# A change to a kernel

A Trainium2 kernel in Tile for eight cores. Each change is traced through the code before it is run; then its result is given, and at the end why.

## The inputs

From the reference program:

~~~python
kernel_name = 'mk_seq_postln_d1_jaxref_r4_318cc2'
_drawn_inputs = setup_float32
def setup_float32(seed: int=0):
    np.random.seed(seed)
    _w = jnp.asarray
    def _L0_attn_setup():
        import jax, jax.numpy as jnp
        import numpy as np
        key = jax.random.key(0)
        ks = jax.random.split(key, 5)
        B, S, D = (1, 1024, 512)
        H, Dh = (16, 128)
        scale = 1.0 / np.sqrt(D).astype(np.float32)
        return {'x': jax.random.normal(ks[0], (B, S, D), dtype=jnp.float32), 'W_K': jax.random.normal(ks[1], (H, Dh, D), dtype=jnp.float32) * scale, 'W_Q': jax.random.normal(ks[2], (H, Dh, D), dtype=jnp.float32) * scale, 'W_V': jax.random.normal(ks[3], (H, Dh, D), dtype=jnp.float32) * scale, 'W_O': jax.random.normal(ks[4], (D, H * Dh), dtype=jnp.float32) * scale}
    _L0_attn_in = _L0_attn_setup()
    def _L0_ffn_setup():
        import jax, jax.numpy as jnp
        import numpy as np
        B, T = (1, 128)
        DIM = 512
        MOE_INTER = 352
        N_EXPERTS = 64
        TOPK = 6
        N_SHARED = 2
        SHARED_INTER = N_SHARED * MOE_INTER
        CAPACITY = 128
        ROUTE_SCALE = 1.0
        key = jax.random.key(0)
        ks = jax.random.split(key, 8)
        def w(k, shape, fan_in):
            return jax.random.normal(k, shape, jnp.float32) * fan_in ** (-0.5)
        return {'x': jax.random.normal(ks[0], (B, T, DIM), jnp.float32), 'gate_w': w(ks[1], (N_EXPERTS, DIM), DIM), 'w1': w(ks[2], (N_EXPERTS, MOE_INTER, DIM), DIM), 'w2': w(ks[3], (N_EXPERTS, DIM, MOE_INTER), MOE_INTER), 'w3': w(ks[4], (N_EXPERTS, MOE_INTER, DIM), DIM), 'sw1': w(ks[5], (SHARED_INTER, DIM), DIM), 'sw2': w(ks[6], (DIM, SHARED_INTER), SHARED_INTER), 'sw3': w(ks[7], (SHARED_INTER, DIM), DIM)}
    _L0_ffn_in = _L0_ffn_setup()
    _d = {'L0_attn_x': _L0_attn_in['x'], 'L0_attn_W_K': _L0_attn_in['W_K'], 'L0_attn_W_Q': _L0_attn_in['W_Q'], 'L0_attn_W_V': _L0_attn_in['W_V'], 'L0_attn_W_O': _L0_attn_in['W_O'], 'L0_ffn_gate_w': _L0_ffn_in['gate_w'], 'L0_ffn_w1': _L0_ffn_in['w1'], 'L0_ffn_w2': _L0_ffn_in['w2'], 'L0_ffn_w3': _L0_ffn_in['w3'], 'L0_ffn_sw1': _L0_ffn_in['sw1'], 'L0_ffn_sw2': _L0_ffn_in['sw2'], 'L0_ffn_sw3': _L0_ffn_in['sw3']}
    _x0 = _d['L0_attn_x']
    _d['L0_attn_x'] = jax.random.normal(jax.random.fold_in(jax.random.key(0), 1), (1, 2048, 512), dtype=_x0.dtype)
    del _x0
    return _d
def setup_float32(seed=0):
    import zlib
    import numpy as np
    out = dict(_drawn_inputs(seed))
    spreads = {}
    factors = {}
    for name, (base, spread) in spreads.items():
        noise = np.random.default_rng([zlib.crc32(name.encode()), seed]).standard_normal(out[name].shape)
        drawn = base * np.exp(spread * noise) if base else spread * noise
        out[name] = jnp.asarray(drawn.astype(out[name].dtype))
    for name, factor in factors.items():
        out[name] = (out[name] * factor).astype(out[name].dtype)
    return out
def setup_inputs():
    return {k: jnp.asarray(v).astype(jnp.bfloat16) for k, v in setup_float32(0).items()}
~~~

## The kernel

This version passes the check below. Parts that the changes do not touch are left out, as marked.

~~~python
import concourse.bass as bass
import concourse.tile as tile
from concourse import mybir
from concourse.kernels.custom_comms.operand import get_peer_info
from concourse.libnrt import ArmIdentity, PhysicalAddress, logical_to_physical_core_id
AX = ("core_a", "core_b", "hbm")
BF = mybir.dt.bfloat16
F32 = mybir.dt.float32
I32 = mybir.dt.int32
U32 = mybir.dt.uint32
ACT = mybir.ActivationFunctionType
OP = mybir.AluOpType
AXX = mybir.AxisListType.X
ET = mybir.EngineType
SAFE_LO, SAFE_HI = 1e-20, 1e30
RG = [list(range(8))]
def input_shard_spec():
    return {
        "L0_attn_W_K": (AX, None, None),
        "L0_attn_W_Q": (AX, None, None),
        "L0_attn_W_V": (AX, None, None),
        "L0_attn_W_O": (None, AX),
# ... lines 23 to 28 left out
    }
def root_routes():
    routes, incs = {}, {}
    for k in range(128):
        arm = ArmIdentity(k, n=128)
        rank = arm.logical % 8
        root = logical_to_physical_core_id(arm.logical - rank)
        peer = get_peer_info(arm.pa, PhysicalAddress.from_phys(root))
        routes[k] = (rank, peer)
        if rank:
            incs[root] = incs.get(root, 0) + bin(peer.peer_dma_mask).count("1")
    return routes, incs
def kernel(tc, ins, outs):
    nc = tc.nc
# ... lines 43 to 45 left out
    WK, WQ, WV, WO = (ins["L0_attn_W_" + s] for s in "KQVO")
# ... lines 47 to 52 left out
    with ExitStack() as st:
        cst = st.enter_context(tc.tile_pool(name="cst", bufs=1))
        ps_b = st.enter_context(tc.tile_pool(name="ps_b", bufs=4, space=bass.MemoryType.PSUM))
        ps_z = st.enter_context(tc.tile_pool(name="ps_z", bufs=4, space=bass.MemoryType.PSUM))
        dr = st.enter_context(tc.tile_pool(name="dr", bufs=1, space=bass.MemoryType.DRAM))
        wk = st.enter_context(tc.tile_pool(name="wk", bufs=1))
        wn = st.enter_context(tc.tile_pool(name="wn", bufs=3))
        pp = st.enter_context(tc.tile_pool(name="pp", bufs=4))
        ident = cst.tile([128, 128], BF, name="ident")
        nc.gpsimd.memset(ident[:], 1.0)
        nc.gpsimd.affine_select(out=ident[:], in_=ident[:], compare_op=OP.is_equal, fill=0.0, base=0,
                                pattern=[[-1, 128]], channel_multiplier=1)
        evac_n = [0]
        def evac(o, i):
            evac_n[0] += 1
            if evac_n[0] % 2:
                nc.vector.tensor_copy(o, i)
            else:
                nc.scalar.copy(o, i)
        wq_ns = []
        for j, W in enumerate((WQ, WK, WV)):
            wq_ns.append(wn.tile([128, 2, 512], BF, name="wq_n%d" % j, tag="a1"))
            (nc.scalar if j % 2 == 0 else nc.sync).dma_start(out=wq_ns[j][:], in_=W.rearrange("h p d -> p h d"))
        x_sbs = [cst.tile([128, 8, 512], BF, name="x_sb%d" % i, tag="big%d" % i) for i in range(2)]
        for j in range(8):
            (nc.scalar if j % 2 else nc.sync).dma_start(out=x_sbs[j // 4][:, 2 * (j % 4):2 * (j % 4) + 2, :],
                              in_=x[256 * j:256 * (j + 1), :].rearrange("(t p) d -> p t d", p=128))
        wo_n = wn.tile([128, 4, 256], BF, name="wo_n", tag="a3")
        nc.scalar.dma_start(out=wo_n[:], in_=WO.rearrange("(a p) f -> p a f", p=128))
        s1_n = wn.tile([88, 2, 512], BF, name="s1_n", tag="a3")
        nc.scalar.dma_start(out=s1_n[:, 0, :], in_=SW1[:, :])
        nc.scalar.dma_start(out=s1_n[:, 1, :], in_=SW3[:, :])
        s2_n = wn.tile([128, 4, 88], BF, name="s2_n", tag="a2")
        nc.scalar.dma_start(out=s2_n[:], in_=SW2.rearrange("(a p) f -> p a f", p=128))
        gw_n = wn.tile([64, 512], BF, name="gw_n", tag="a2")
        nc.scalar.dma_start(out=gw_n[:], in_=GW[:, :])
        x_own = cst.tile([128, 2, 512], BF, name="x_own", tag="x_own")
        for c in range(2):
            nc.sync.dma_start(out=x_own[:, c, :], in_=x[bass.ds(pid * 128 + c * 1024, 128), :])
        Xd = dr.tile([2048, 512], BF, name="Xd")
        Pd = dr.tile([2176, 512], BF, name="Pd")
        triu = cst.tile([128, 128], BF, name="triu")
# ... lines 95 to 97 left out
        mhalf = cst.tile([128, 1], F32, name="mhalf")
        nc.gpsimd.memset(mhalf[:], -0.5)
        onef = cst.tile([128, 1], F32, name="onef")
        nc.gpsimd.memset(onef[:], 1.0)
        ones = cst.tile([128, 128], BF, name="ones")
        nc.gpsimd.memset(ones[:], 1.0)
        io16 = cst.tile([128, 16], F32, name="io16")
        nc.gpsimd.iota(io16[:], pattern=[[1, 16]], base=0, channel_multiplier=0, allow_small_or_imprecise_dtypes=True)
        tok2 = cst.tile([128, 2], F32, name="tok2")
        nc.gpsimd.iota(tok2[:], pattern=[[1, 2]], base=0, channel_multiplier=2, allow_small_or_imprecise_dtypes=True)
        qpos = cst.tile([128, 16], F32, name="qpos")
        nc.gpsimd.iota(qpos[:], pattern=[[128, 16]], base=0, channel_multiplier=1, allow_small_or_imprecise_dtypes=True)
        t256 = cst.tile([128, 8, 64], BF, name="t256")
        nc.gpsimd.iota(t256[:], pattern=[[256, 8], [0, 64]], base=0, channel_multiplier=0, allow_small_or_imprecise_dtypes=True)
        dump = cst.tile([128, 1], F32, name="dump")
        nc.gpsimd.iota(dump[:], pattern=[[0, 1]], base=2048, channel_multiplier=1, allow_small_or_imprecise_dtypes=True)
        bd = cst.tile([128, 8, 8], F32, name="bd")
# ... lines 115 to 119 left out
        hm = cst.tile([128, 16], F32, name="hm")
# ... lines 121 to 124 left out
        wT = cst.tile([128, 3, 4, 256], BF, name="wT")
        for j in range(3):
            t = ps_b.tile([128, 4, 256], BF, name="tr", tag="b")
            for h in range(2):
                for dk in range(4):
                    nc.tensor.transpose(t[:, dk, h * 128:(h + 1) * 128], wq_ns[j][:, h, dk * 128:(dk + 1) * 128], ident[:])
            evac(wT[:, j, :, :], t[:])
        xTs = [cst.tile([128, 4, 1024], BF, name="xT%d" % i, tag="big%d" % (2 + i)) for i in range(2)]
        def xpose(tt):
            t = ps_b.tile([128, 4, 256], BF, name="tr", tag="b")
            for a in range(2):
                for dk in range(4):
                    nc.tensor.transpose(t[:, dk, a * 128:(a + 1) * 128], x_sbs[tt // 4][:, 2 * (tt % 4) + a, dk * 128:(dk + 1) * 128], ident[:])
            evac(xTs[tt // 4][:, :, (tt % 4) * 256:(tt % 4 + 1) * 256], t[:])
        qT = cst.tile([128, 2, 2048], BF, name="qT", tag="big5")
        kT = cst.tile([128, 2, 2048], BF, name="kT", tag="big6")
        v1 = cst.tile([128, 16, 2, 129], BF, name="v1", tag="big7")
        nc.vector.memset(v1[:, :, :, 128:129], 1.0)
        def qkv(g):
            for j, dst in ((0, qT), (1, kT)):
                for h in range(2):
                    m = ps_b.tile([128, 512], F32, name="mm", tag="b")
                    for dk in range(4):
                        nc.tensor.matmul(m[:], lhsT=wT[:, j, dk, h * 128:(h + 1) * 128],
                                         rhs=xTs[g // 2][:, dk, (g % 2) * 512:(g % 2 + 1) * 512], start=dk == 0, stop=dk == 3)
                    evac(dst[:, h, g * 512:(g + 1) * 512], m[:])
            for tp in range(2):
                m = ps_b.tile([128, 2, 256], F32, name="mm", tag="b")
                for a in range(2):
                    t = g * 4 + tp * 2 + a
                    for dk in range(4):
                        nc.tensor.matmul(m[:, a, :], lhsT=xTs[t // 8][:, dk, (t % 8) * 128:(t % 8 + 1) * 128], rhs=wT[:, 2, dk, :],
                                         start=dk == 0, stop=dk == 3)
                t0 = g * 4 + tp * 2
                evac(v1[:, t0:t0 + 2, :, 0:128], m[:].rearrange("p a (h e) -> p a h e", h=2))
        SC = 1.0 / float(128.0) ** 0.5
        zTs = [cst.tile([128, 8, 2, 128], BF, name="zT%d" % c, tag="zT%d" % c) for c in range(2)]
        rsums = [cst.tile([128, 2, 8], F32, name="rsum%d" % c) for c in range(2)]
        flags = {}
        def guard_flag(c):
            ok = wk.tile([128, 2, 16], F32, name="ok")
            okc = wk.tile([128, 1], F32, name="okc")
            rs = rsums[c][:].rearrange("p h t -> p (h t)")
            nc.vector.tensor_scalar(ok[:, 0, :], rs, SAFE_LO, None, op0=OP.is_ge)
            nc.vector.scalar_tensor_tensor(ok[:, 1, :], rs, SAFE_HI, ok[:, 0, :], op0=OP.is_le, op1=OP.mult, accum_out=okc[:])
            m = ps_b.tile([128, 512], F32, name="mm", tag="b")
            nc.tensor.matmul(m[0:1, 0:1], lhsT=okc[:], rhs=onef[:], start=True, stop=True)
            flags[c] = cst.tile([1, 1], I32, name="cnt%d" % c)
            nc.vector.tensor_copy(flags[c][:], m[0:1, 0:1])
        def guard(c):
            v = nc.values_load(flags[c][:], min_val=0, max_val=2048)
            with tc.If(v < 2048):
                for h in range(2):
                    with tc.For_i(0, 8, 1) as qt:
                        safe_attn(c, h, qt)
        def safe_attn(c, h, qt):
            nch = 2 * c + 2
            mx = wk.tile([128, 4], F32, name="mx")
            nb = wk.tile([128, 1], F32, name="nb")
            thr = wk.tile([128, 1], F32, name="thr")
            nc.vector.tensor_copy(thr[:], qpos[:, bass.ds(qt + c * 8, 1)])
            rm = wk.tile([128, 2, 512], F32, name="rm", tag="zr")
            r, mk = rm[:, 0, :], rm[:, 1, :]
            def scores(j):
                s = ps_b.tile([128, 512], F32, name="s", tag="b")
                nc.tensor.matmul(s[:], lhsT=qT[:, h, bass.ds(qt * 128 + c * 1024, 128)], rhs=kT[:, h, j * 512:(j + 1) * 512],
                                 start=True, stop=True)
                nc.gpsimd.iota(mk, pattern=[[1, 512]], base=j * 512, channel_multiplier=0, allow_small_or_imprecise_dtypes=True)
                nc.vector.tensor_scalar(mk, mk, thr[:], -3e38, op0=OP.is_gt, op1=OP.mult)
                nc.vector.tensor_tensor(r, s[:], mk, op=OP.add)
# ... lines 195 to 198 left out
            z = ps_z.tile([128, 2, 256], F32, name="z", tag="z")
            for j in range(nch):
                scores(j)
                nc.vector.tensor_scalar(r, r, nb[:], None, op0=OP.subtract)
                P = pp.tile([128, 512], BF, name="P")
                nc.scalar.activation(P[:], r, ACT.Exp, scale=SC)
                t = ps_b.tile([128, 4, 128], BF, name="tr", tag="b")
                for a in range(4):
                    nc.tensor.transpose(t[:, a, :], P[:, a * 128:(a + 1) * 128], ident[:])
                PT = pp.tile([128, 512], BF, name="P")
                nc.vector.tensor_copy(PT[:], t[:].rearrange("p a q -> p (a q)"))
                for a in range(4):
                    k = 4 * j + a
                    nc.tensor.matmul(z[:, 0, 0:129], lhsT=PT[:, a * 128:(a + 1) * 128], rhs=v1[:, k, h, :],
                                     start=k == 0, stop=k == 4 * nch - 1)
            nc.vector.reciprocal(nb[:], z[:, 0, 128:129])
            zn = pp.tile([128, 512], BF, name="P")
            nc.vector.tensor_scalar(zn[:, 0:128], z[:, 0, 0:128], nb[:], None, op0=OP.mult)
            t = ps_b.tile([128, 4, 128], BF, name="tr", tag="b")
            nc.tensor.transpose(t[:, 0, :], zn[:, 0:128], ident[:])
            nc.vector.tensor_copy(zTs[c][:, bass.ds(qt, 1), h, :], t[:, 0:1, :])
        def attn(g, h):
            c = g // 2
            zz = [ps_z.tile([128, 2, 256], F32, name="z", tag="z") for _ in range(2)]
            kts = list(range(4 * g, 4 * g + 4)) + list(range(4 * g))
            for kt in kts:
                off = max(0, kt - 4 * g) * 128
                s = ps_b.tile([128, 512], F32, name="s", tag="b")
                nc.tensor.matmul(s[:, off:512], lhsT=kT[:, h, kt * 128:(kt + 1) * 128],
                                 rhs=qT[:, h, g * 512 + off:(g + 1) * 512], start=True, stop=True)
                P = pp.tile([128, 512], BF, name="P")
                nc.scalar.activation(P[:, off:512], s[:, off:512], ACT.Exp, scale=SC)
                if kt >= 4 * g:
                    nc.gpsimd.affine_select(out=P[:, off:off + 128], in_=P[:, off:off + 128], compare_op=OP.is_ge,
                                            fill=0.0, base=0, pattern=[[1, 128]], channel_multiplier=-1)
                for qt in range(off // 128, 4):
                    last = kts[-1] if g > 0 else 4 * g + qt
                    nc.tensor.matmul(zz[qt // 2][:, qt % 2, 0:129], lhsT=P[:, qt * 128:(qt + 1) * 128], rhs=v1[:, kt, h, :],
                                     start=kt == 4 * g and qt % 2 == 0, stop=kt == last, skip_group_check=True)
            zn = wk.tile([128, 4, 128], BF, name="zn", bufs=2)
            for i in range(2):
                rec = wk.tile([128, 2], F32, name="rec", bufs=2)
                rs = rsums[c][:, h, (g % 2) * 4 + 2 * i:(g % 2) * 4 + 2 * i + 2]
                nc.vector.tensor_copy(rs, zz[i][:, :, 128])
                nc.vector.reciprocal(rec[:], rs)
                nc.vector.tensor_tensor(zn[:, 2 * i:2 * i + 2, :], zz[i][:, :, 0:128],
                                        rec[:].unsqueeze(2).to_broadcast([128, 2, 128]), op=OP.mult)
            t = ps_b.tile([128, 4, 128], BF, name="tr", tag="b")
            for qt in range(4):
                nc.tensor.transpose(t[:, qt, :], zn[:, qt, :], ident[:])
            r0 = (g % 2) * 4
            nc.vector.tensor_copy(zTs[c][:, r0:r0 + 4, h, :], t[:])
        for tt in range(4):
            xpose(tt)
        for g in range(2):
            qkv(g)
        pk = cst.tile([128, 2240], BF, name="pk", tag="pk")
        nc.gpsimd.memset(pk[:, 1728:2240], 0.0)
        for a2 in range(1):
            t = ps_b.tile([128, 2, 512], BF, name="tr", tag="b")
            for h in range(2):
                for a in range(4):
                    nc.tensor.transpose(t[:, h, a * 128:(a + 1) * 128], wo_n[:, a, h * 128:(h + 1) * 128], ident[:])
            evac(pk[:, 0:1024].rearrange("p (h d) -> p h d", h=2), t[:])
            t = ps_b.tile([128, 2, 4, 88], BF, name="tr", tag="b")
            for w in range(2):
                for dk in range(4):
                    nc.tensor.transpose(t[:, w, dk, :], s1_n[:, w, dk * 128:(dk + 1) * 128], ident[0:88, 0:88])
            evac(pk[:, 1024:1728].rearrange("p (w k i) -> p w k i", w=2, k=4), t[:])
            t = ps_b.tile([128, 512], BF, name="tr", tag="b")
            for a in range(4):
                nc.tensor.transpose(t[0:88, a * 128:(a + 1) * 128], s2_n[:, a, :], ident[:])
            evac(pk[0:88, 1728:2240], t[0:88, :])
        wpk = cst.tile([128, 8, 2240], BF, name="wpk", tag="wpk")
        with tc.collective(replica_groups=RG, shared_outs=[wpk[:]], sems=1, stream="w") as cc:
            inc = cc.remote_dma_broadcast_einops(wpk[:], pk[:], remote_sem=cc.sems[0], repeat="R p f -> S p R f")
            cc.wait_inc(cc.sems[0], inc, acquire=[wpk[:]])
        gwT = cst.tile([128, 4, 64], BF, name="gwT")
        t = ps_b.tile([128, 4, 64], BF, name="tr", tag="b")
        for dk in range(4):
            nc.tensor.transpose(t[:, dk, :], gw_n[:, dk * 128:(dk + 1) * 128], ident[0:64, 0:64])
        evac(gwT[:], t[:])
        x1 = cst.tile([128, 2, 512], F32, name="x1", tag="pk")
        x1T = cst.tile([128, 4, 2, 128], BF, name="x1T")
        ABs = []
        Ms = []
        def layernorm(dst, src, tag):
            stt = wk.tile([128, 6], F32, name="st")
            nc.vector.bn_stats(stt[:], src)
            mv = wk.tile([128, 2], F32, name="mv")
            nc.vector.bn_aggr(mv[:], stt[:])
            rs = wk.tile([128, 1], F32, name="rs")
            nc.vector.tensor_scalar(rs[:], mv[:, 1:2], 1e-5, None, op0=OP.add)
            nc.gpsimd.tensor_tensor(rs[:], rs[:], mhalf[:], op=OP.pow)
            nc.vector.tensor_scalar(dst, src, mv[:, 0:1], rs[:], op0=OP.subtract, op1=OP.mult)
        zrs = {}
        def send_z(c):
            zr = zrs[c] = wk.tile([128, 8, 2, 128], BF, name="zr")
            with tc.collective(replica_groups=RG, shared_outs=[zr[:]], sems=1, stream="z%d" % c) as cc:
                inc = cc.remote_dma_broadcast_einops(
                    zr[:].rearrange("p r h t -> p r (h t)"), zTs[c][:].rearrange("p s h t -> p s (h t)"),
                    remote_sem=cc.sems[0], rearrange="R p S f -> S p R f")
                cc.wait_inc(cc.sems[0], inc, acquire=[zr[:]])
        xbs = {}
        def oproj(c):
            zr = zrs[c]
            m = ps_b.tile([128, 512], F32, name="mm", tag="b")
            for s in range(8):
                for h in range(2):
                    nc.tensor.matmul(m[:], lhsT=zr[:, s, h, :], rhs=wpk[:, s, h * 512:(h + 1) * 512],
                                     start=s == 0 and h == 0, stop=s == 7 and h == 1)
            r = wk.tile([128, 512], F32, name="res")
            nc.vector.tensor_tensor(r[:], m[:], x_own[:, c, :], op=OP.add)
            layernorm(x1[:, c, :], r[:], "a%d" % c)
            xb = xbs[c] = wk.tile([128, 512], BF, name="xb")
            nc.vector.tensor_copy(xb[:], x1[:, c, :])
            with tc.collective(replica_groups=RG, shared_outs=[Xd[:]], sems=1, stream="x%d" % c) as cc:
                inc = cc.remote_dma_broadcast_einops(
                    Xd[:].rearrange("(r p c) f -> p r c f", p=128, c=2)[:, :, c, :], xb[:],
                    remote_sem=cc.sems[0], repeat="R p f -> S p R f", exact_deps=True)
                cc.wait_inc(cc.sems[0], inc, acquire=[Xd[:]])
        Ges = {}
        def router(c):
            xb = xbs[c]
            t = ps_b.tile([128, 4, 128], BF, name="tr", tag="b")
            for dk in range(4):
                nc.tensor.transpose(t[:, dk, :], xb[:, dk * 128:(dk + 1) * 128], ident[:])
            nc.scalar.copy(x1T[:, :, c, :], t[:])
            m = ps_b.tile([128, 512], F32, name="mm", tag="b")
            for dk in range(4):
                nc.tensor.matmul(m[:, 0:64], lhsT=x1T[:, dk, c, :], rhs=gwT[:, dk, :], start=dk == 0, stop=dk == 3)
            lg = wk.tile([128, 64], F32, name="lg")
            nc.vector.tensor_copy(lg[:], m[:, 0:64])
            t8 = wk.tile([128, 8], F32, name="t8")
            nc.vector.max(t8[:], lg[:])
            nm = wk.tile([128, 1], F32, name="nm")
            nc.vector.tensor_scalar(nm[:], t8[:, 0:1], -1.0, None, op0=OP.mult)
            ex = wk.tile([128, 64], F32, name="ex")
            sm = wk.tile([128, 1], F32, name="sm")
            nc.scalar.activation(ex[:], lg[:], ACT.Exp, bias=nm[:], accum_out=sm[:])
            rc = wk.tile([128, 1], F32, name="rc")
            nc.vector.reciprocal(rc[:], sm[:])
            nc.vector.tensor_scalar(ex[:], ex[:], rc[:], 1e-30, op0=OP.mult, op1=OP.max)
            G = wk.tile([128, 64], BF, name="G")
            nc.vector.scalar_tensor_tensor(G[:], lg[:], t8[:, 5:6], ex[:], op0=OP.is_ge, op1=OP.mult)
            m = ps_b.tile([128, 512], BF, name="tr", tag="b")
            nc.tensor.transpose(m[0:64, 0:128], G[:], ident[:])
            GT = wk.tile([64, 128], BF, name="GT")
            nc.vector.tensor_copy(GT[:], m[0:64, 0:128])
            Ge = Ges[c] = wk.tile([8, 8, 128], BF, name="Ge")
            with tc.collective(replica_groups=RG, shared_outs=[Ge[:]], sems=1, stream="g%d" % c) as cc:
                inc = cc.remote_dma_broadcast_einops(Ge[:], GT[:], remote_sem=cc.sems[0],
                                                     rearrange="R (S e) t -> S e R t")
                cc.wait_inc(cc.sems[0], inc, acquire=[Ge[:]])
        def slots(c):
            Ge = Ges[c]
            m = ps_b.tile([128, 512], BF, name="tr", tag="b")
            for T in range(8):
                nc.tensor.transpose(m[:, T * 8:(T + 1) * 8], Ge[:, T, :], ident[0:8, 0:8])
            M = cst.tile([128, 64], BF, name="M%d" % c)
            nc.vector.tensor_scalar(M[:], m[:, 0:64], 0.0, None, op0=OP.is_gt)
            Gt = wk.tile([128, 64], F32, name="Gt")
            nc.scalar.copy(Gt[:], m[:, 0:64])
            Ms.append(M)
            m = ps_b.tile([128, 512], F32, name="mm", tag="b")
            first = True
            if c == 1:
                for T in range(8):
                    nc.tensor.matmul(m[:, 0:64], lhsT=ones[:], start=first, stop=False, skip_group_check=True,
                                     rhs=Ms[0][:, T * 8:(T + 1) * 8].unsqueeze(1).to_broadcast([128, 8, 8]))
                    first = False
            nc.tensor.matmul(m[:, 0:64], lhsT=triu[:], rhs=M[:], start=first, stop=False, skip_group_check=True)
            for T in range(7):
                k = 7 - T
                nc.tensor.matmul(m[:, (T + 1) * 8:64], lhsT=ones[:], start=False, stop=T == 6, skip_group_check=True,
                                 rhs=M[:, T * 8:(T + 1) * 8].unsqueeze(1).to_broadcast([128, k, 8]))
            pf = wk.tile([128, 64], F32, name="pf")
            nc.vector.tensor_scalar(pf[:], M[:], -4096.0, 4095.0, op0=OP.mult, op1=OP.add)
            pi = wk.tile([128, 64], I32, name="pi")
            nc.vector.tensor_tensor(pi[:], pf[:], m[:, 0:64], op=OP.add)
            hi = wk.tile([128, 64], I32, name="hi")
            lo = wk.tile([128, 64], I32, name="lo")
            nc.vector.tensor_scalar(lo[:], pi[:], 7, None, op0=OP.bitwise_and)
            nc.vector.tensor_scalar(hi[:], pi[:], 3, None, op0=OP.arith_shift_right)
            B = wk.tile([128, 8, 4, 64], BF, name="B%d" % c, bufs=1)
            B0 = B[:, :, 0, :].rearrange("p t (e l) -> p t e l", e=8)
            nc.vector.tensor_tensor(B0, lo[:].rearrange("p (t e) -> p t e", t=8).unsqueeze(3).to_broadcast([128, 8, 8, 8]),
                                    io16[:, 0:8].unsqueeze(1).unsqueeze(1).to_broadcast([128, 8, 8, 8]), op=OP.is_equal)
            A = wk.tile([128, 64, 16], BF, name="A%d" % c, bufs=1)
            nc.vector.tensor_tensor(A[:], hi[:].unsqueeze(2).to_broadcast([128, 64, 16]),
                                    io16[:].unsqueeze(1).to_broadcast([128, 64, 16]), op=OP.is_equal)
            nc.vector.tensor_scalar(B[:, :, 1, :], B[:, :, 0, :], tok2[:, c:c + 1], None, op0=OP.mult)
            nc.vector.tensor_tensor(B[:, :, 2, :], B[:, :, 0, :], t256[:], op=OP.mult)
            nc.vector.tensor_tensor(B[:, :, 3, :].rearrange("p t (e l) -> p t e l", e=8), B0,
                                    Gt[:].rearrange("p (t e) -> p t e", t=8).unsqueeze(3).to_broadcast([128, 8, 8, 8]), op=OP.mult)
            ABs.append((A, B))
        zero = wk.tile([128, 512], BF, name="xg", bufs=8)
        nc.gpsimd.memset(zero[:], 0.0)
        nc.sync.dma_start(out=Pd[:].rearrange("(a p) f -> p a f", p=128),
                          in_=zero[:].unsqueeze(1).to_broadcast([128, 17, 512]))
        w13T, w2T = {}, {}
        def wexp(e):
            a1 = wn.tile([128, 2, 2, 512], BF, name="a1")
            a3 = wn.tile([96, 2, 512], BF, name="a3")
            a2 = wn.tile([128, 4, 352], BF, name="a2")
            for w, W in enumerate((W1, W3)):
                nc.sync.dma_start(out=a1[:, w, :, :], in_=W[e, 0:256, :].rearrange("(a p) d -> p a d", p=128))
                nc.sync.dma_start(out=a3[:, w, :], in_=W[e, 256:352, :])
            nc.sync.dma_start(out=a2[:], in_=W2[e].rearrange("(a p) i -> p a i", p=128))
            tE = cst.tile([128, 4352], BF, name="wE%d" % e, tag="big%d" % e)
            t13 = tE[:, 0:2816].rearrange("p (w k i) -> p w k i", w=2, k=4)
            t2 = tE[:, 2816:4352].rearrange("p (c d) -> p c d", c=3)
            for w in range(2):
                t = ps_b.tile([128, 4, 256], BF, name="tr", tag="b")
                for a in range(2):
                    for dk in range(4):
                        nc.tensor.transpose(t[:, dk, a * 128:(a + 1) * 128], a1[:, w, a, dk * 128:(dk + 1) * 128], ident[:])
                evac(t13[:, w, :, 0:256], t[:])
            t = ps_b.tile([128, 2, 4, 96], BF, name="tr", tag="b")
            for w in range(2):
                for dk in range(4):
                    nc.tensor.transpose(t[:, w, dk, :], a3[:, w, dk * 128:(dk + 1) * 128], ident[0:96, 0:96])
            evac(t13[:, :, :, 256:352], t[:])
            t = ps_b.tile([128, 2, 512], BF, name="tr", tag="b")
            for ic in range(2):
                for a in range(4):
                    nc.tensor.transpose(t[:, ic, a * 128:(a + 1) * 128], a2[:, a, ic * 128:(ic + 1) * 128], ident[:])
            evac(t2[:, 0:2, :], t[:])
            t = ps_b.tile([128, 512], BF, name="tr", tag="b")
            for a in range(4):
                nc.tensor.transpose(t[0:96, a * 128:(a + 1) * 128], a2[:, a, 256:352], ident[:])
            evac(t2[0:96, 2, :], t[0:96, :])
            w13T[e] = t13
            w2T[e] = t2
        base = cst.tile([128, 2, 512], F32, name="base", tag="zT1")
        hs = cst.tile([88, 8, 256], BF, name="hs", tag="zT0")
        def shared_h(s):
            m1 = ps_b.tile([128, 512], F32, name="mm", tag="b")
            for w in range(2):
                for dk in range(4):
                    o = 1024 + w * 352 + dk * 88
                    nc.tensor.matmul(m1[0:88, w * 256:(w + 1) * 256], lhsT=wpk[:, s, o:o + 88],
                                     rhs=x1T[:, dk, :, :].rearrange("p c t -> p (c t)"), start=dk == 0, stop=dk == 3)
            sg = wk.tile([88, 256], F32, name="sg", bufs=2)
            nc.scalar.activation(sg[:], m1[0:88, 0:256], ACT.Silu)
            nc.vector.tensor_tensor(hs[:, s, :], sg[:], m1[0:88, 256:512], op=OP.mult)
        for h in range(2):
            for g in range(2):
                attn(g, h)
        guard_flag(0)
        for tt in range(4, 8):
            xpose(tt)
        qkv(2)
        guard(0)
        send_z(0)
        qkv(3)
        oproj(0)
        attn(2, 0)
        router(0)
        attn(2, 1)
        slots(0)
        attn(3, 0)
        attn(3, 1)
        guard_flag(1)
        guard(1)
        send_z(1)
        wexp(0)
        wexp(1)
        wexp(2)
        oproj(1)
        wexp(3)
        router(1)
        wexp(4)
        slots(1)
        for i in range(4):
            shared_h(i)
        m = ps_b.tile([128, 512], F32, name="mm", tag="b")
        n = 0
        for c in range(2):
            A, B = ABs[c]
# ... lines 479 to 482 left out
        Dm = wk.tile([128, 4, 8, 8], F32, name="Dm", bufs=1)
        nc.vector.tensor_tensor(Dm[:], m[:, 0:256].rearrange("p (v e l) -> p v e l", v=4, e=8),
                                bd[:].unsqueeze(1).to_broadcast([128, 4, 8, 8]), op=OP.mult)
        D = wk.tile([128, 4, 8], F32, name="D", bufs=1)
        nc.vector.tensor_reduce(D[:], Dm[:].rearrange("p v e l -> p v l e"), axis=AXX, op=OP.add)
        L = wk.tile([128, 4, 16, 8], F32, name="L", bufs=1, tag="res")
        nc.vector.tensor_tensor(L[:], D[:].unsqueeze(2).to_broadcast([128, 4, 16, 8]),
                                hm[:].unsqueeze(1).unsqueeze(3).to_broadcast([128, 4, 16, 8]), op=OP.mult)
        m = ps_b.tile([128, 512], F32, name="mm", tag="b")
# ... lines 492 to 494 left out
        S = cst.tile([128, 4, 8], F32, name="S")
        nc.vector.tensor_copy(S[:].rearrange("p v e -> p (v e)"), m[:, 0:32])
        idf = wk.tile([128, 8], F32, name="idf")
        nc.vector.tensor_tensor(idf[:], S[:, 1, :], S[:, 2, :], op=OP.add)
        idg = cst.tile([128, 8], U32, name="idg")
        nc.vector.tensor_copy(idg[:], idf[:])
        nv = wk.tile([128, 8], F32, name="nv")
        nc.vector.tensor_scalar(nv[:], S[:, 0, :], -1.0, 1.0, op0=OP.mult, op1=OP.add)
        ids = cst.tile([128, 8], U32, name="ids")
        nc.vector.scalar_tensor_tensor(ids[:], nv[:], dump[:], idf[:], op0=OP.mult, op1=OP.add)
        xgs = []
        for e in range(8):
            xg = wk.tile([128, 512], BF, name="xg", bufs=8)
            nc.gpsimd.indirect_dma_start(out=xg[:], out_offset=None, in_=Xd[:],
                                         in_offset=bass.IndirectOffsetOnAxis(ap=idg[:, e:e + 1], axis=0))
            xgs.append(xg)
        for i in range(4, 8):
            shared_h(i)
        for c in range(2):
            m = ps_b.tile([128, 512], F32, name="mm", tag="b")
            for s in range(8):
                nc.tensor.matmul(m[:], lhsT=hs[:, s, c * 128:(c + 1) * 128], rhs=wpk[0:88, s, 1728:2240],
                                 start=s == 0, stop=s == 7)
            nc.vector.tensor_tensor(base[:, c, :], m[:], x1[:, c, :], op=OP.add)
        xes, hhs = {}, {}
        def exp_in(e):
            t = ps_b.tile([128, 4, 128], BF, name="tr", tag="b")
            for dk in range(4):
                nc.tensor.transpose(t[:, dk, :], xgs[e][:, dk * 128:(dk + 1) * 128], ident[:])
            xes[e] = wk.tile([128, 4, 128], BF, name="xe", bufs=3)
            nc.vector.tensor_copy(xes[e][:], t[:])
        def exp_up(e):
            hh = [ps_z.tile([128, 3, 128], F32, name="hh", tag="z") for _ in range(2)]
            for w in range(2):
                for ic in range(3):
                    n = 128 if ic < 2 else 96
                    for dk in range(4):
                        nc.tensor.matmul(hh[w][0:n, ic, :], lhsT=w13T[e][:, w, dk, ic * 128:ic * 128 + n], rhs=xes[e][:, dk, :],
                                         start=dk == 0, stop=dk == 3)
            sg = wk.tile([128, 3, 128], F32, name="sge", bufs=2)
            hT = wk.tile([128, 3, 128], BF, name="hT", bufs=2)
            for (a, b, n) in ((0, 2, 128), (2, 3, 96)):
                nc.scalar.activation(sg[0:n, a:b, :], hh[0][0:n, a:b, :], ACT.Silu)
                nc.vector.tensor_tensor(hT[0:n, a:b, :], sg[0:n, a:b, :], hh[1][0:n, a:b, :], op=OP.mult)
            hhs[e] = hT
        def exp_down(e):
            m = ps_b.tile([128, 512], F32, name="mm", tag="b")
            for ic in range(3):
                n = 128 if ic < 2 else 96
                nc.tensor.matmul(m[:], lhsT=hhs[e][0:n, ic, :], rhs=w2T[e][0:n, ic, :], start=ic == 0, stop=ic == 2)
            y = wk.tile([128, 512], BF, name="y", bufs=3)
            nc.scalar.mul(y[:], m[:], S[:, 3, e:e + 1])
            nc.gpsimd.indirect_dma_start(out=Pd[:], out_offset=bass.IndirectOffsetOnAxis(ap=ids[:, e:e + 1], axis=0),
                                         in_=y[:], in_offset=None, compute_op=OP.add)
        with tc.manual_schedule(engines={ET.PE}):
            exp_in(0)
            exp_in(1)
            exp_up(0)
            for e in range(8):
                if e + 5 < 8:
                    wexp(e + 5)
# ... lines 556 to 560 left out
        pro = cst.tile([128, 9, 1024], BF, name="pro", tag="wpk")
        pr, oe = pro[:, 8, :], pro[:, 0:8, :]
        ob = cst.tile([128, 1024], BF, name="ob", tag="x_own")
        Pv = Pd[0:2048, :].rearrange("(s h p c) f -> h s p (c f)", s=8, h=2, c=2)
        with tc.collective(replica_groups=RG, shared_outs=[pr], shared_ins=[Pd[0:2048, :]], sems=2, stream="p") as cc:
            for hf in range(2):
                pp_ = pr[64 * hf:64 * hf + 64, :]
                inc = cc.remote_dma_broadcast_einops(pp_, Pv[hf], remote_sem=cc.sems[hf], reduce="R S p f -> S p f", op=OP.add)
                cc.wait_inc(cc.sems[hf], inc, acquire=[pp_], acquire_for_writing=[Pd[0:2048, :]])
        with tc.collective(replica_groups=RG, shared_outs=[oe], sems=2, stream="o") as cc:
            for hf in range(2):
                P = slice(64 * hf, 64 * hf + 64)
                rr = wk.tile([128, 2, 512], F32, name="rr", tag="zr")
                st2 = wk.tile([128, 2, 6], F32, name="st2", bufs=2)
                mv2 = wk.tile([128, 2, 2], F32, name="mv2", bufs=2)
                rs2 = wk.tile([128, 2], F32, name="rs2", bufs=2)
                nb2 = wk.tile([128, 2], F32, name="nb2", bufs=2)
# ... lines 578 to 600 left out
~~~

## The check

Each version is built for the chip and then run in the instruction-level simulator with its race detector on. The run must end, and the outputs must be finite and agree with the reference within bounds. A version can fail by a data race, a semaphore race, a deadlock, NaN or inf, wrong values, a read of memory that it has not written, or a refusal by the build. The simulator fills memory that was never written with NaN and refuses most reads of bytes that still belong to an earlier tile. Tile gives a tile its slot at its first write; tiles of one tag take their slots in the order in which the code first writes them, while other ready work may be reordered; a deadlock over slots is found when the kernel is built. The race detector takes semaphore waits and drains, with what follows from them, as order. Queue order serves between TensorE's matmuls and transposes, except in the row-tile case below; on another engine it does not order a compute instruction's write after an earlier compute instruction's read, whatever the distance. It also counts as data races, when nothing orders them, two engines on one PSUM bank and 32-partition quadrant, reads included; two matmuls from different row tiles of one tiling mode into one bank and quadrant; and two Pool instructions in which different Q7 cores both read or both write the same 16 partitions, the cores being counted from each operand's start partition. A wait on an engine's compute instruction covers its earlier compute instructions. Most reads of SBUF or PSUM bytes last written under another tensor's name are refused, padding included.

## Change 1, to the kernel above

~~~diff
--- before.py
+++ after.py
@@ -52,12 +52,12 @@
     from contextlib import ExitStack
     with ExitStack() as st:
         cst = st.enter_context(tc.tile_pool(name="cst", bufs=1))
-        ps_b = st.enter_context(tc.tile_pool(name="ps_b", bufs=4, space=bass.MemoryType.PSUM))
-        ps_z = st.enter_context(tc.tile_pool(name="ps_z", bufs=4, space=bass.MemoryType.PSUM))
+        ps_b = st.enter_context(tc.tile_pool(name="ps_b", bufs=5, space=bass.MemoryType.PSUM))
+        ps_z = st.enter_context(tc.tile_pool(name="ps_z", bufs=3, space=bass.MemoryType.PSUM))
         dr = st.enter_context(tc.tile_pool(name="dr", bufs=1, space=bass.MemoryType.DRAM))
         wk = st.enter_context(tc.tile_pool(name="wk", bufs=1))
         wn = st.enter_context(tc.tile_pool(name="wn", bufs=3))
-        pp = st.enter_context(tc.tile_pool(name="pp", bufs=4))
+        pp = st.enter_context(tc.tile_pool(name="pp", bufs=5))
         ident = cst.tile([128, 128], BF, name="ident")
         nc.gpsimd.memset(ident[:], 1.0)
         nc.gpsimd.affine_select(out=ident[:], in_=ident[:], compare_op=OP.is_equal, fill=0.0, base=0,
@@ -140,15 +140,15 @@
         kT = cst.tile([128, 2, 2048], BF, name="kT", tag="big6")
         v1 = cst.tile([128, 16, 2, 129], BF, name="v1", tag="big7")
         nc.vector.memset(v1[:, :, :, 128:129], 1.0)
-        def qkv(g):
-            for j, dst in ((0, qT), (1, kT)):
-                for h in range(2):
-                    m = ps_b.tile([128, 512], F32, name="mm", tag="b")
-                    for dk in range(4):
-                        nc.tensor.matmul(m[:], lhsT=wT[:, j, dk, h * 128:(h + 1) * 128],
-                                         rhs=xTs[g // 2][:, dk, (g % 2) * 512:(g % 2 + 1) * 512], start=dk == 0, stop=dk == 3)
-                    evac(dst[:, h, g * 512:(g + 1) * 512], m[:])
-            for tp in range(2):
+        def qkv_units(g, dve_only=False):
+            ev = nc.vector.tensor_copy if dve_only else evac
+            def qk(j, dst, h):
+                m = ps_b.tile([128, 512], F32, name="mm", tag="b")
+                for dk in range(4):
+                    nc.tensor.matmul(m[:], lhsT=wT[:, j, dk, h * 128:(h + 1) * 128],
+                                     rhs=xTs[g // 2][:, dk, (g % 2) * 512:(g % 2 + 1) * 512], start=dk == 0, stop=dk == 3)
+                ev(dst[:, h, g * 512:(g + 1) * 512], m[:])
+            def vv(tp):
                 m = ps_b.tile([128, 2, 256], F32, name="mm", tag="b")
                 for a in range(2):
                     t = g * 4 + tp * 2 + a
@@ -156,7 +156,9 @@
                         nc.tensor.matmul(m[:, a, :], lhsT=xTs[t // 8][:, dk, (t % 8) * 128:(t % 8 + 1) * 128], rhs=wT[:, 2, dk, :],
                                          start=dk == 0, stop=dk == 3)
                 t0 = g * 4 + tp * 2
-                evac(v1[:, t0:t0 + 2, :, 0:128], m[:].rearrange("p a (h e) -> p a h e", h=2))
+                ev(v1[:, t0:t0 + 2, :, 0:128], m[:].rearrange("p a (h e) -> p a h e", h=2))
+            return [lambda j=j, dst=dst, h=h: qk(j, dst, h) for h in range(2) for j, dst in ((0, qT), (1, kT))] + \
+                [lambda tp=tp: vv(tp) for tp in range(2)]
         SC = 1.0 / float(128.0) ** 0.5
         zTs = [cst.tile([128, 8, 2, 128], BF, name="zT%d" % c, tag="zT%d" % c) for c in range(2)]
         rsums = [cst.tile([128, 2, 8], F32, name="rsum%d" % c) for c in range(2)]
@@ -217,41 +219,66 @@
             t = ps_b.tile([128, 4, 128], BF, name="tr", tag="b")
             nc.tensor.transpose(t[:, 0, :], zn[:, 0:128], ident[:])
             nc.vector.tensor_copy(zTs[c][:, bass.ds(qt, 1), h, :], t[:, 0:1, :])
-        def attn(g, h):
-            c = g // 2
-            zz = [ps_z.tile([128, 2, 256], F32, name="z", tag="z") for _ in range(2)]
-            kts = list(range(4 * g, 4 * g + 4)) + list(range(4 * g))
-            for kt in kts:
+        def attention(groups, fillers, lead=2):
+            tiles = []
+            for g, h in groups:
+                kts = list(range(4 * g, 4 * g + 4)) + list(range(4 * g))
+                tiles += [(g, h, kt, kts) for kt in kts]
+            Ps, zzs, late = {}, {}, {}
+            def score(i):
+                g, h, kt, kts = tiles[i]
                 off = max(0, kt - 4 * g) * 128
                 s = ps_b.tile([128, 512], F32, name="s", tag="b")
                 nc.tensor.matmul(s[:, off:512], lhsT=kT[:, h, kt * 128:(kt + 1) * 128],
                                  rhs=qT[:, h, g * 512 + off:(g + 1) * 512], start=True, stop=True)
-                P = pp.tile([128, 512], BF, name="P")
+                P = Ps[i] = pp.tile([128, 512], BF, name="P")
                 nc.scalar.activation(P[:, off:512], s[:, off:512], ACT.Exp, scale=SC)
                 if kt >= 4 * g:
                     nc.gpsimd.affine_select(out=P[:, off:off + 128], in_=P[:, off:off + 128], compare_op=OP.is_ge,
                                             fill=0.0, base=0, pattern=[[1, 128]], channel_multiplier=-1)
-                for qt in range(off // 128, 4):
+            def pv(i):
+                g, h, kt, kts = tiles[i]
+                if kt == kts[0]:
+                    zzs[g, h] = [ps_z.tile([128, 2, 256], F32, name="z", tag="z") for _ in range(2)]
+                zz, P = zzs[g, h], Ps.pop(i)
+                for qt in range(max(0, kt - 4 * g), 4):
                     last = kts[-1] if g > 0 else 4 * g + qt
                     nc.tensor.matmul(zz[qt // 2][:, qt % 2, 0:129], lhsT=P[:, qt * 128:(qt + 1) * 128], rhs=v1[:, kt, h, :],
                                      start=kt == 4 * g and qt % 2 == 0, stop=kt == last, skip_group_check=True)
-            zn = wk.tile([128, 4, 128], BF, name="zn", bufs=2)
-            for i in range(2):
-                rec = wk.tile([128, 2], F32, name="rec", bufs=2)
-                rs = rsums[c][:, h, (g % 2) * 4 + 2 * i:(g % 2) * 4 + 2 * i + 2]
-                nc.vector.tensor_copy(rs, zz[i][:, :, 128])
-                nc.vector.reciprocal(rec[:], rs)
-                nc.vector.tensor_tensor(zn[:, 2 * i:2 * i + 2, :], zz[i][:, :, 0:128],
-                                        rec[:].unsqueeze(2).to_broadcast([128, 2, 128]), op=OP.mult)
-            t = ps_b.tile([128, 4, 128], BF, name="tr", tag="b")
-            for qt in range(4):
-                nc.tensor.transpose(t[:, qt, :], zn[:, qt, :], ident[:])
-            r0 = (g % 2) * 4
-            nc.vector.tensor_copy(zTs[c][:, r0:r0 + 4, h, :], t[:])
-        for tt in range(4):
-            xpose(tt)
+                if kt == kts[-1]:
+                    c = g // 2
+                    zn = wk.tile([128, 4, 128], BF, name="zn", bufs=2)
+                    for a in range(2):
+                        rec = wk.tile([128, 2], F32, name="rec", bufs=2)
+                        rs = rsums[c][:, h, (g % 2) * 4 + 2 * a:(g % 2) * 4 + 2 * a + 2]
+                        nc.vector.tensor_copy(rs, zz[a][:, :, 128])
+                        nc.vector.reciprocal(rec[:], rs)
+                        nc.vector.tensor_tensor(zn[:, 2 * a:2 * a + 2, :], zz[a][:, :, 0:128],
+                                                rec[:].unsqueeze(2).to_broadcast([128, 2, 128]), op=OP.mult)
+                    def flip():
+                        t = ps_b.tile([128, 4, 128], BF, name="tr", tag="b")
+                        for qt in range(4):
+                            nc.tensor.transpose(t[:, qt, :], zn[:, qt, :], ident[:])
+                        r0 = (g % 2) * 4
+                        nc.vector.tensor_copy(zTs[c][:, r0:r0 + 4, h, :], t[:])
+                    late[min(i + 2, len(tiles) - 1)] = flip
+            for i in range(-lead, len(tiles)):
+                if i + lead < len(tiles):
+                    score(i + lead)
+                if i >= 0:
+                    pv(i)
+                    for f in fillers.get(i, ()):
+                        f()
+                    if i in late:
+                        late.pop(i)()
+            for i in sorted(k for k in fillers if k >= len(tiles)):
+                for f in fillers[i]:
+                    f()
         for g in range(2):
-            qkv(g)
+            xpose(2 * g)
+            xpose(2 * g + 1)
+            for u in qkv_units(g):
+                u()
         pk = cst.tile([128, 2240], BF, name="pk", tag="pk")
         nc.gpsimd.memset(pk[:, 1728:2240], 0.0)
         for a2 in range(1):
@@ -397,7 +424,8 @@
         nc.sync.dma_start(out=Pd[:].rearrange("(a p) f -> p a f", p=128),
                           in_=zero[:].unsqueeze(1).to_broadcast([128, 17, 512]))
         w13T, w2T = {}, {}
-        def wexp(e):
+        def wexp_units(e, dve_only=False):
+            ev = nc.vector.tensor_copy if dve_only else evac
             a1 = wn.tile([128, 2, 2, 512], BF, name="a1")
             a3 = wn.tile([96, 2, 512], BF, name="a3")
             a2 = wn.tile([128, 4, 352], BF, name="a2")
@@ -405,73 +433,95 @@
                 nc.sync.dma_start(out=a1[:, w, :, :], in_=W[e, 0:256, :].rearrange("(a p) d -> p a d", p=128))
                 nc.sync.dma_start(out=a3[:, w, :], in_=W[e, 256:352, :])
             nc.sync.dma_start(out=a2[:], in_=W2[e].rearrange("(a p) i -> p a i", p=128))
-            tE = cst.tile([128, 4352], BF, name="wE%d" % e, tag="big%d" % e)
-            t13 = tE[:, 0:2816].rearrange("p (w k i) -> p w k i", w=2, k=4)
-            t2 = tE[:, 2816:4352].rearrange("p (c d) -> p c d", c=3)
-            for w in range(2):
+            tE = {}
+            def views():
+                if not tE:
+                    w = cst.tile([128, 4352], BF, name="wE%d" % e, tag="big%d" % e)
+                    tE[0] = w13T[e] = w[:, 0:2816].rearrange("p (w k i) -> p w k i", w=2, k=4)
+                    tE[1] = w2T[e] = w[:, 2816:4352].rearrange("p (c d) -> p c d", c=3)
+                return tE[0], tE[1]
+            def up(w):
                 t = ps_b.tile([128, 4, 256], BF, name="tr", tag="b")
                 for a in range(2):
                     for dk in range(4):
                         nc.tensor.transpose(t[:, dk, a * 128:(a + 1) * 128], a1[:, w, a, dk * 128:(dk + 1) * 128], ident[:])
-                evac(t13[:, w, :, 0:256], t[:])
-            t = ps_b.tile([128, 2, 4, 96], BF, name="tr", tag="b")
-            for w in range(2):
-                for dk in range(4):
-                    nc.tensor.transpose(t[:, w, dk, :], a3[:, w, dk * 128:(dk + 1) * 128], ident[0:96, 0:96])
-            evac(t13[:, :, :, 256:352], t[:])
-            t = ps_b.tile([128, 2, 512], BF, name="tr", tag="b")
-            for ic in range(2):
+                ev(views()[0][:, w, :, 0:256], t[:])
+            def up_rest():
+                t = ps_b.tile([128, 2, 4, 96], BF, name="tr", tag="b")
+                for w in range(2):
+                    for dk in range(4):
+                        nc.tensor.transpose(t[:, w, dk, :], a3[:, w, dk * 128:(dk + 1) * 128], ident[0:96, 0:96])
+                ev(views()[0][:, :, :, 256:352], t[:])
+            def down():
+                t = ps_b.tile([128, 2, 512], BF, name="tr", tag="b")
+                for ic in range(2):
+                    for a in range(4):
+                        nc.tensor.transpose(t[:, ic, a * 128:(a + 1) * 128], a2[:, a, ic * 128:(ic + 1) * 128], ident[:])
+                ev(views()[1][:, 0:2, :], t[:])
+            def down_rest():
+                t = ps_b.tile([128, 512], BF, name="tr", tag="b")
                 for a in range(4):
-                    nc.tensor.transpose(t[:, ic, a * 128:(a + 1) * 128], a2[:, a, ic * 128:(ic + 1) * 128], ident[:])
-            evac(t2[:, 0:2, :], t[:])
-            t = ps_b.tile([128, 512], BF, name="tr", tag="b")
-            for a in range(4):
-                nc.tensor.transpose(t[0:96, a * 128:(a + 1) * 128], a2[:, a, 256:352], ident[:])
-            evac(t2[0:96, 2, :], t[0:96, :])
-            w13T[e] = t13
-            w2T[e] = t2
+                    nc.tensor.transpose(t[0:96, a * 128:(a + 1) * 128], a2[:, a, 256:352], ident[:])
+                ev(views()[1][0:96, 2, :], t[0:96, :])
+            return [lambda: up(0), lambda: up(1), up_rest, down, down_rest]
+        def wexp(e):
+            for u in wexp_units(e):
+                u()
         base = cst.tile([128, 2, 512], F32, name="base", tag="zT1")
         hs = cst.tile([88, 8, 256], BF, name="hs", tag="zT0")
-        def shared_h(s):
-            m1 = ps_b.tile([128, 512], F32, name="mm", tag="b")
-            for w in range(2):
-                for dk in range(4):
-                    o = 1024 + w * 352 + dk * 88
-                    nc.tensor.matmul(m1[0:88, w * 256:(w + 1) * 256], lhsT=wpk[:, s, o:o + 88],
-                                     rhs=x1T[:, dk, :, :].rearrange("p c t -> p (c t)"), start=dk == 0, stop=dk == 3)
-            sg = wk.tile([88, 256], F32, name="sg", bufs=2)
-            nc.scalar.activation(sg[:], m1[0:88, 0:256], ACT.Silu)
-            nc.vector.tensor_tensor(hs[:, s, :], sg[:], m1[0:88, 256:512], op=OP.mult)
-        for h in range(2):
-            for g in range(2):
-                attn(g, h)
-        guard_flag(0)
-        for tt in range(4, 8):
-            xpose(tt)
-        qkv(2)
+        def shared_h(c, s2):
+            m1 = ps_b.tile([128, 2, 2, 128], F32, name="mm", tag="b")
+            for a in range(2):
+                for w in range(2):
+                    for dk in range(4):
+                        o = 1024 + w * 352 + dk * 88
+                        nc.tensor.matmul(m1[0:88, w, a, :], lhsT=wpk[:, 2 * s2 + a, o:o + 88], rhs=x1T[:, dk, c, :],
+                                         start=dk == 0, stop=dk == 3)
+            sg = wk.tile([88, 2, 128], F32, name="sg", bufs=2)
+            nc.scalar.activation(sg[:], m1[0:88, 0, :, :], ACT.Silu)
+            nc.vector.tensor_tensor(hs[:, 2 * s2:2 * s2 + 2, c * 128:(c + 1) * 128], sg[:], m1[0:88, 1, :, :], op=OP.mult)
+        def shared_out(c):
+            m = ps_b.tile([128, 512], F32, name="mm", tag="b")
+            for s in range(8):
+                nc.tensor.matmul(m[:], lhsT=hs[:, s, c * 128:(c + 1) * 128], rhs=wpk[0:88, s, 1728:2240],
+                                 start=s == 0, stop=s == 7)
+            nc.vector.tensor_tensor(base[:, c, :], m[:], x1[:, c, :], op=OP.add)
+        manual = {"engines": {ET.PE}}
+        fill = {}
+        units = [lambda tt=tt: xpose(tt) for tt in (4, 5)] + qkv_units(2, True) + [lambda tt=tt: xpose(tt) for tt in (6, 7)] + \
+            qkv_units(3, True)
+        for n, u in enumerate(units):
+            fill.setdefault(n + 2 + n // 2, []).append(u)
+        with tc.manual_schedule(**manual):
+            attention([(0, 0), (0, 1), (1, 0), (1, 1)], fill)
+            guard_flag(0)
         guard(0)
         send_z(0)
-        qkv(3)
-        oproj(0)
-        attn(2, 0)
-        router(0)
-        attn(2, 1)
-        slots(0)
-        attn(3, 0)
-        attn(3, 1)
-        guard_flag(1)
+        fill = {}
+        for e in range(4):
+            for n, u in enumerate(wexp_units(e, True)):
+                fill.setdefault((1, 16, 36, 46)[e] + 2 * n, []).append(u)
+        fill[26] = [lambda: oproj(0)]
+        fill.setdefault(44, []).append(lambda: router(0))
+        fill.setdefault(54, []).append(lambda: slots(0))
+        with tc.manual_schedule(**manual):
+            attention([(2, 0), (2, 1), (3, 0), (3, 1)], fill)
+            guard_flag(1)
         guard(1)
         send_z(1)
-        wexp(0)
-        wexp(1)
-        wexp(2)
-        oproj(1)
-        wexp(3)
-        router(1)
-        wexp(4)
-        slots(1)
-        for i in range(4):
-            shared_h(i)
+        with tc.manual_schedule(**manual):
+            for e in range(4, 8):
+                wexp(e)
+            oproj(1)
+            for i in range(4):
+                shared_h(0, i)
+            router(1)
+            shared_out(0)
+            for i in range(2):
+                shared_h(1, i)
+            slots(1)
+            for i in range(2, 4):
+                shared_h(1, i)
         m = ps_b.tile([128, 512], F32, name="mm", tag="b")
         n = 0
         for c in range(2):
@@ -508,14 +558,7 @@
             nc.gpsimd.indirect_dma_start(out=xg[:], out_offset=None, in_=Xd[:],
                                          in_offset=bass.IndirectOffsetOnAxis(ap=idg[:, e:e + 1], axis=0))
             xgs.append(xg)
-        for i in range(4, 8):
-            shared_h(i)
-        for c in range(2):
-            m = ps_b.tile([128, 512], F32, name="mm", tag="b")
-            for s in range(8):
-                nc.tensor.matmul(m[:], lhsT=hs[:, s, c * 128:(c + 1) * 128], rhs=wpk[0:88, s, 1728:2240],
-                                 start=s == 0, stop=s == 7)
-            nc.vector.tensor_tensor(base[:, c, :], m[:], x1[:, c, :], op=OP.add)
+        shared_out(1)
         xes, hhs = {}, {}
         def exp_in(e):
             t = ps_b.tile([128, 4, 128], BF, name="tr", tag="b")
@@ -551,8 +594,6 @@
             exp_in(1)
             exp_up(0)
             for e in range(8):
-                if e + 5 < 8:
-                    wexp(e + 5)
                 if e + 2 < 8:
                     exp_in(e + 2)
                 if e + 1 < 8:
~~~

### Trace

1. The hunks, in order.
 - Pools: `ps_b` 4→5 banks, `ps_z` 4→3, `pp` 4→5 buffers.
 - `qkv` becomes `qkv_units`, six closures writing `qT`, `kT`, `v1`.
 - `attn` becomes `attention` with `lead=2`, `fillers` and a delayed `flip`. It touches tags "b", "z", "P", "zn", "rec".
 - The head interleaves `xpose` with `qkv_units`.
 - `wexp` becomes `wexp_units`: DMAs at the call, `wE%d` created lazily, five units.
 - `shared_h(c, s2)` and `shared_out(c)` split the shared expert by token half.
 - The main order now uses three `manual_schedule` blocks over PE.
 - The late `shared_h` loop is replaced by `shared_out(1)`, and `wexp(e + 5)` leaves the last loop.

2. PSUM size. 5 + 3 = 8 tiles. `m` [128,512] F32 is 2048 bytes, `t` [128,4,256] BF is 2048, `z` [128,2,256] F32 is 2048, `hh` [128,3,128] F32 is 1536. Eight banks of 2 KiB exist, so the split is exact.

3. SBUF: `pp` grows by 512·2 = 1024 bytes. Does it still fit in 224−16, about 208 KiB?
 - `cst`: eight big slots 8·8704 = 69632, `wpk` 35840, zT slots 8192, `wT` 6144, `pk` 4480, `x_own` and `x1T` 4096, the rest about 3520. Near 131904.
 - `wk`: B and A 12288, `xg` 8192, `zr` 4096, `xe`, `sge`, `y` 3072 each, `zn`, `res`, `Ge`, `sg` 2048 each, `hT` 1536, the rest about 5280. Near 48800.
 - `wn`: 12288 + 6144 + 8448 = 26880. `pp`: 5120.
 - Sum 212704, leaving about 100 bytes. The left-out lines could hold further tiles, and only small ones would fit. The printed total fits; the margin stays a risk.

4. `qkv_units` against `xpose`. Head: `xpose(0)`, `xpose(1)` fill `xTs[0]` columns 0..511, read by g=0; then `xpose(2)`, `(3)` fill 512..1023 for g=1. Fillers: `xpose(4)`, `(5)`, six g=2 units, `xpose(6)`, `(7)`, six g=3 units. g=2 reads `xTs[1]` columns 0..511, and its `vv` uses t=8..11, t%8=0..3; g=3 reads 512..1023. Every byte is written earlier in PE order, and Tile adds the evacuation waits. The lambdas bind their values by default arguments.

5. Filler positions. First attention: 4+4+8+8 = 24 tiles. `n + 2 + n // 2` for n=0..15 gives 2, 3, 5, 6, … 23, 24. Index 24 is beyond the loop; does a unit get lost? `sorted(k for k in fillers if k >= len(tiles))` runs it. Second: 12+12+16+16 = 56 tiles. Weights sit at 1..9, 16..24, 36..44 and 46..54; `fill[26] = ` overwrites no entry, and `setdefault` appends at 44 and 54.

6. The pipeline. i=−2 scores tile 0, i=−1 scores tile 1, i=0 scores 2 and then runs `pv(0)`. At most three P tiles await use against five slots. The middle trip i=10 scores 12, the first tile of (2,1), before `pv(10)`. At i=53 the last tile, 55, is scored. `Ps.pop(i)` finds each tile. Exp writes `off:512` and `pv` starts at qt = off//128, so no unwritten column of P is read.

7. Accumulation. At kt=4g, off is 0: qt 0 and 2 start each bank, qt 1 and 3 come without start. The Trainium skill's page on PSUM says a start clears the bits of the whole bank in the written quadrants, after which a matmul without start overwrites. The sequence therefore sets fresh data in both halves, and later kts accumulate. `s` and filler tiles are in other banks.

8. `ps_z` with three slots. Group 0 takes slots 0, 1; group 1 takes 2, 0; group 2 takes 1, 2. Could PE block itself? A group's second tile needs the previous group's first, which is released by `tensor_copy(rs, zz[a]…)` and the DVE multiply. Those depend only on already issued matmuls; `flip` reads `zn`, not `zz`. In the expert loop `hh` for e+1 waits on Silu of e and multiply of e−1; `hT` (2) waits on an `exp_down` issued earlier. No cycle.

9. `flip`. Groups end at 3, 7, 15, 23, so flips run at 5, 9, 17, and min(25,23)=23, popped in the same trip since `if i in late` follows `pv`. The second attention flips at 13, 25, 41, 55. `g`, `h`, `c`, `zn` are locals of each `pv` call. Two `zn` buffers are enough.

10. Fixed PE order against other cores. `oproj(0)` at 26 waits for `zr`, sent before this block; `router(0)` at 44 waits for `xb`; `slots(0)` at 54 waits for `Ge`, whose senders ran at 44. Every core has the same order, and no wait needs later PE work of a peer.

11. Weight loads. `a1` order: three `wq_n`, then e0..e3; e3 takes e0's slot, freed by `up(0)`, `up(1)` at 1 and 3. `a3` and `a2` of e3 likewise wait on e0 (5, 7, 9). e3's first unit is at 46, so the frees precede it. `views()` creates `wE%d` at the first evacuation: big0 and big1 after all `xpose`, big2 and big3 after all qkv. wE5..7 replace `qT`, `kT`, `v1` after `guard(1)`, the last reader. All `w13T` entries exist before `exp_up`.

12. Shared expert. `m1` [128,2,2,128] F32 is one bank; each (a, w) group finishes its four matmuls before the next start, so cleared bits harm nothing finished. `sg` and `m1[0:88, 1, :, :]` are [88,2,128], one PSUM input on DVE. The multiply needs `sg`, so Silu's read of the bank precedes it.
 `shared_h(0, 0..3)` writes s=0..7 before `shared_out(0)`; `shared_h(1, 0..3)` before `shared_out(1)`. Half 0 of `x1T` comes from `router(0)`, half 1 from `router(1)`.

13. `base` now lands earlier in zT1's slot; may `send_z(1)` still be reading it? `base` is a new tile of tag "zT1", whose first write Tile holds for the release of `zTs[1]`, dependent on all its accessors, the send included. `hs` over `zTs[0]` goes the same way. Single-buffered `xb`, `zr` are reused by c=1 only after `router(0)`, `oproj(0)`.

14. Weighing. No race, wrong index or slot cycle came out. The riskiest new access is PE's fixed-order use of three z banks, closed by the DVE release in `pv`. The residual risk is SBUF space, about 100 bytes by the printed tiles, which would show as a build refusal. The forecast is a pass.

Verdict before the run: it passes the check (chance of passing: 77 in 100).

### Result

The version passed the check.

## Why change 1 passed

A near version read memory that it had not written, or went out of bounds:

~~~text
concourse.bass_interp.WorkerFailure: Worker process crashed during simulation: 1 (exit code 1), 2 (exit code 1), 3 (exit code 1), 4 (exit code 1), 5 (exit code 1), 6 (exit code 1), 7 (exit code 1), 8 (exit code 1)
Worker 1 raised RuntimeError: Attempt to read data for sbuf tensor v1_238 (id: 33) accessed memory that's partially uninitialized
(The other workers' errors are in this exception's `raised`, and on stderr.)
~~~

From that version to this one:

~~~diff
--- before.py
+++ after.py
@@ -272,4 +272,7 @@
                     if i in late:
                         late.pop(i)()
+            for i in sorted(k for k in fillers if k >= len(tiles)):
+                for f in fillers[i]:
+                    f()
         for g in range(2):
             xpose(2 * g)
~~~

The easiest place to break was the last filler of the first attention. `units` has 2 + 6 + 2 + 6 = 16 entries, placed at `n + 2 + n // 2`, so n=15 lands on 24. The four groups hold 4 + 4 + 8 + 8 = 24 tiles, so the main loop's last index is 23. Entry 24 is `vv(1)` of g=3, which writes `v1[:, 14:16, :, 0:128]`.

The lines that keep it are `for i in sorted(k for k in fillers if k >= len(tiles)):` and the two below it: they run what is left over, before the second attention.

The near version lacks just those three lines. There tiles 14 and 15 of `v1` hold only the ones column from `nc.vector.memset(v1[:, :, :, 128:129], 1.0)`, which fits "partially uninitialized" and the name `v1_238`. The message does not name the reader. Likely it is the `pv` matmul of g=3 with `rhs=v1[:, kt, h, :]` at kt=14, the first of the two that its order reaches.

The rule comes from the code (a dictionary entry that no index visits emits nothing) and from the stated check that refuses unwritten reads.

On a chip. No chip run of this version is shown, and a pass in the simulator leaves that open.

The trace in hindsight. Step 5 decided it: it recounted 24 tiles against index 24, asked whether a unit gets lost, and closed that with the `sorted` loop. The near version's run confirms that this line is needed.

Recounted, the filler positions, flip trips, P and z slots and load-buffer order agree with the code. Step 14 names the three z banks as riskiest; the run shows the leftover filler to be a real break point, which step 14 does not list.

Step 3 counts the printed tiles only and gives its remainders as "about", so its margin of about 100 bytes is an estimate; the pass settles only that the build found room. Step 8's remark on `hT` rests on the left-out tail of the expert loop.

To carry over. When work is moved into fillers keyed by loop position, compute the largest key against the loop's last index and find the line that runs any remainder; then name which bytes the last unit writes and who reads them.
